# Key/value weight folding in the prologue: half of the chunks move their base-weight addition from the TensorEngine to VectorE, ScalarE and GpSimd

A Trainium2 kernel in raw Bass, reviewed for correctness before it was run.

## The reference

~~~python
import numpy as np
import jax
import jax.numpy as jnp
def _softmax(x, axis=-1):
    return jax.nn.softmax(x, axis=axis)
def _gelu(x):
    return jax.nn.gelu(x, approximate=True)
def _silu(x):
    return jax.nn.silu(x)
def _sigmoid(x):
    return jax.nn.sigmoid(x)
def _layernorm(x, axis=-1, eps=1e-05):
    m = jnp.mean(x, axis=axis, keepdims=True)
    v = jnp.var(x, axis=axis, keepdims=True)
    return (x - m) / jnp.sqrt(v + eps)
def _scatter_add(tgt, idx, src, axis=0):
    return tgt.at[idx].add(src)
def _segment_sum(src, seg, n):
    return jax.ops.segment_sum(src, seg, n)
kernel_name = 'mk_xattn_seq_d1_seqx_r4_582dd6'
def setup_inputs(seed: int=0):
    np.random.seed(seed)
    _w = jnp.asarray
    def _rec_inputs():
        import jax
        import jax.numpy as jnp
        _rk = jax.random.key(seed)
        x = -0.0003929 + 0.9999 * jax.random.normal(jax.random.fold_in(_rk, 1), (8, 256, 1024), jnp.float32)
        _lenS = 256 - jax.random.randint(jax.random.fold_in(_rk, 7), (8,), 0, max(1, 256 // 4) + 1, jnp.int32)
        _lenS2 = 256 - jax.random.randint(jax.random.fold_in(_rk, 8), (8,), 0, max(1, 256 // 4) + 1, jnp.int32)
        _ctx_4096P = jax.random.normal(jax.random.fold_in(_rk, 11), (8, 16, 1024), jnp.float32)
        _ctx_4096c = jax.random.dirichlet(jax.random.fold_in(_rk, 511), 0.3 * jnp.ones((16,), jnp.float32), (8, 256))
        _ctx_4096t = jnp.einsum('bsk,bkd->bsd', _ctx_4096c, _ctx_4096P)
        _ctx_4096t = _ctx_4096t * jax.lax.rsqrt(jnp.mean(jnp.square(_ctx_4096t)) + 1e-12) * 0.953939
        ctx_4096 = 2.81802e-05 + 1.00001 * (_ctx_4096t + 0.3 * jax.random.normal(jax.random.fold_in(_rk, 611), (8, 256, 1024), jnp.float32))
        return (x, ctx_4096)
    x, ctx_4096 = _rec_inputs()
    def _L0_xattn_setup():
        import jax, jax.numpy as jnp
        import numpy as np
        H = 1024
        NH = 32
        NKV = 8
        HD = H // NH
        R = 16
        SCALING = 32.0 / 16.0
        def _lora_linear(x, W, A, B):
            return x @ W + SCALING * (x @ A @ B)
        key = jax.random.key(seed)
        ks = jax.random.split(key, 16)
        d = {'hidden_states': jax.random.normal(ks[0], (4, 256, H), jnp.float32), 'traces': jax.random.normal(ks[1], (4, 256, H), jnp.float32), 'Wq': jax.random.normal(ks[2], (H, H), jnp.float32) * 0.02, 'Aq': jax.random.normal(ks[3], (H, R), jnp.float32) * 0.02, 'Bq': jax.random.normal(ks[4], (R, H), jnp.float32) * 0.02, 'Wk': jax.random.normal(ks[5], (H, NKV * HD), jnp.float32) * 0.02, 'Ak': jax.random.normal(ks[6], (H, R), jnp.float32) * 0.02, 'Bk': jax.random.normal(ks[7], (R, NKV * HD), jnp.float32) * 0.02, 'Wv': jax.random.normal(ks[8], (H, NKV * HD), jnp.float32) * 0.02, 'Av': jax.random.normal(ks[9], (H, R), jnp.float32) * 0.02, 'Bv': jax.random.normal(ks[10], (R, NKV * HD), jnp.float32) * 0.02, 'Wo': jax.random.normal(ks[11], (H, H), jnp.float32) * 0.02, 'Ao': jax.random.normal(ks[12], (H, R), jnp.float32) * 0.02, 'Bo': jax.random.normal(ks[13], (R, H), jnp.float32) * 0.02}
        return d
    _L0_xattn_all = _L0_xattn_setup()
    _L0_xattn_in = {k: v for k, v in _L0_xattn_all.items() if k in ('Wq', 'Aq', 'Bq', 'Wk', 'Ak', 'Bk', 'Wv', 'Av', 'Bv', 'Wo', 'Ao', 'Bo')}
    del _L0_xattn_all
    return {'x': x, 'ctx_4096': ctx_4096, 'L0_xattn_Wq': _L0_xattn_in['Wq'], 'L0_xattn_Aq': _L0_xattn_in['Aq'], 'L0_xattn_Bq': _L0_xattn_in['Bq'], 'L0_xattn_Wk': _L0_xattn_in['Wk'], 'L0_xattn_Ak': _L0_xattn_in['Ak'], 'L0_xattn_Bk': _L0_xattn_in['Bk'], 'L0_xattn_Wv': _L0_xattn_in['Wv'], 'L0_xattn_Av': _L0_xattn_in['Av'], 'L0_xattn_Bv': _L0_xattn_in['Bv'], 'L0_xattn_Wo': _L0_xattn_in['Wo'], 'L0_xattn_Ao': _L0_xattn_in['Ao'], 'L0_xattn_Bo': _L0_xattn_in['Bo']}
def reference(x, ctx_4096, L0_xattn_Wq, L0_xattn_Aq, L0_xattn_Bq, L0_xattn_Wk, L0_xattn_Ak, L0_xattn_Bk, L0_xattn_Wv, L0_xattn_Av, L0_xattn_Bv, L0_xattn_Wo, L0_xattn_Ao, L0_xattn_Bo):
    import jax
    import jax.numpy as jnp
    def _L0_xattn_ref(hidden_states, traces, Wq, Aq, Bq, Wk, Ak, Bk, Wv, Av, Bv, Wo, Ao, Bo):
        import jax, jax.numpy as jnp
        import numpy as np
        H = 1024
        NH = 32
        NKV = 8
        HD = H // NH
        R = 16
        SCALING = 32.0 / 16.0
        def _lora_linear(x, W, A, B):
            return x @ W + SCALING * (x @ A @ B)
        bsz, q_len, _ = hidden_states.shape
        t_len = traces.shape[1]
        groups = NH // NKV
        q = _lora_linear(hidden_states, Wq, Aq, Bq).reshape(bsz, q_len, NH, HD)
        q = jnp.transpose(q, (0, 2, 1, 3))
        k = _lora_linear(traces, Wk, Ak, Bk).reshape(bsz, t_len, NKV, HD)
        v = _lora_linear(traces, Wv, Av, Bv).reshape(bsz, t_len, NKV, HD)
        k = jnp.transpose(k, (0, 2, 1, 3))
        v = jnp.transpose(v, (0, 2, 1, 3))
        k = jnp.repeat(k, groups, axis=1)
        v = jnp.repeat(v, groups, axis=1)
        scores = jnp.einsum('bhqd,bhtd->bhqt', q, k) / jnp.sqrt(jnp.asarray(HD, q.dtype))
        attn = jax.nn.softmax(scores, axis=-1)
        context = jnp.einsum('bhqt,bhtd->bhqd', attn, v)
        context = jnp.transpose(context, (0, 2, 1, 3)).reshape(bsz, q_len, H)
        out = _lora_linear(context, Wo, Ao, Bo)
        return hidden_states + out
    x = _L0_xattn_ref(x, ctx_4096, L0_xattn_Wq, L0_xattn_Aq, L0_xattn_Bq, L0_xattn_Wk, L0_xattn_Ak, L0_xattn_Bk, L0_xattn_Wv, L0_xattn_Av, L0_xattn_Bv, L0_xattn_Wo, L0_xattn_Ao, L0_xattn_Bo)
    return x
_drawn_inputs = setup_inputs
def setup_inputs(seed=0):
    import zlib
    import numpy as np
    out = dict(_drawn_inputs(seed))
    spreads = {}
    factors = {'L0_xattn_Aq': 8.0, 'L0_xattn_Bq': 8.0, 'L0_xattn_Ak': 8.0, 'L0_xattn_Bk': 8.0}
    for name, (base, spread) in spreads.items():
        noise = np.random.default_rng([zlib.crc32(name.encode()), seed]).standard_normal(out[name].shape)
        drawn = base * np.exp(spread * noise) if base else spread * noise
        out[name] = jnp.asarray(drawn.astype(out[name].dtype))
    for name, factor in factors.items():
        out[name] = (out[name] * factor).astype(out[name].dtype)
    return out
~~~

## The kernel before

This version passed the check below.

Parts that the change does not touch are left out, as marked.

~~~python
from contextlib import ExitStack
import concourse.bass as bass
from concourse import mybir
P = 128
NB = 8
S = 256
D = 1024
KT = D // P
HD = 32
NG = 8
GH = 4
KV = NG * HD
R = 4
LORA_SCALE = 2.0
SCORE_SCALE = float(HD) ** -0.5
SLOTS = 4 * NG
AHEAD = 4
RING = 4
M_ROWS = 8
TURN = 1
LORA_O_SLOTS = (18, 19, 20, 22, 23, 24, 26, 27, 28)
SPLIT_SLOTS = ((3, 7, 8, 11), (3, 8, 12, 16))
LOW_SLOTS = (15, 16, 18, 19)
FIRST_SPLIT = (29, 30, 31, 32)
KM = 3 * HD + M_ROWS
FIRST = 3
GROUP_MM = 3 * KT
FILL = 9
DMA = 16
F32 = mybir.dt.float32
F32R = mybir.dt.float32r
ALU = mybir.AluOpType
ACT = mybir.ActivationFunctionType
AXIS = mybir.AxisListType.X
PROLOGUE = [("k", 0, 0), ("k", 1, 0), ("q", 0, 0), ("v", 0, 0), ("q", 1, 0), ("q", 2, 0),
            ("q", 3, 0), ("v", 1, 0)]
PRO_V = 3
PRO_Q = (2, 4, 5, 6)
BODY = [("q", 4, 0), ("q", 5, 0), ("q", 6, 0), ("q", 7, 0), ("k", 0, 1), ("k", 1, 1),
        ("q", 0, 1), ("q", 1, 1), ("q", 2, 1), ("q", 3, 1), ("v", 0, 1), ("v", 1, 1)]
LAST = [g for g in BODY if g[2] == 0]
PRO = len(PROLOGUE)
PER = len(BODY)
SPLITS_PER = sum(g[0] != "v" for g in BODY)
SPLITS_PRO = sum(g[0] != "v" for g in PROLOGUE)
assert PER * GROUP_MM == SLOTS * FILL
FOLD_KV, FOLD_Q, FOLD_O = 0, KT, 3 * KT
FOLDS = 5 * KT
WARM_UP = 32
FOLD_SLOTS = (4, 5, 8, 9, 12, 13, 16, 17) + tuple(range(20, 28))
LAST_FILL = 6
OUT_SLOT = 18
OUT_STEPS = (2, 2, 5, 5, 5, 5, 5, 5, 5, 5, 4, 6, 6, 6, 6, 6, 6, 6, 6)
assert sum(OUT_STEPS) == 4 * GROUP_MM
OUT_ROWS = (24, 29, 33, 37)
EARLY, EARLY_FILL = 6, 7
PRODUCTS = (("A11", "B11", 0), ("S4", "B22", 1), ("S2", "T2", 6), ("A12", "B21", 7), ("S3", "T3", 2),
            ("S1", "T1", 3), ("A22", "T4", 4))
P1, P3, P6, P2, P7, P5, P4 = range(7)
ADDED = ("S1", "S2", "S4", "S3")
T1_SLOTS = (30, 30, 31, 31, 33, 33, 34, 34, 35, 36, 36, 37)
WEAVE = (((),) + ((("v", 3),),) * 3 + ((("q", 3),),) * 3 + ((("q", 6),),)
         + ((("q", 9),), (("v", 9),), (("v", 6), ("n", 3)), (("n", 9),), (("n", 9),), (("n", 9),), (("n", 9),), (("n", 9),)))
W_RING = 10
KV_ROWS, Q_ROWS = 96, 80
SUM_RING = 4
def xattn(nc, xt, ct, xn, wq, wkv, wo, akv, bkv, aq, bq, a4o, b4o, out):
    with ExitStack() as ctx:
        def sb(name, shape, dt):
            return ctx.enter_context(nc.sbuf_tensor(name, shape, dt))
        def sem(name):
            return ctx.enter_context(nc.semaphore(name))
        w_hl = [sb("w_hi", [P, KT, D], F32R), sb("w_lo", [P, KT, D], F32R)]
        wkv_both = sb("wkv_both", [P, 2, KT, 2 * KV], F32R)
        x_both = sb("x_both", [P, 2, KT, S], F32R)
        c_both = sb("c_both", [P, 2, KT, S], F32R)
        wkv_hl, x_hl, c_hl = ([t[:, i] for i in range(2)] for t in (wkv_both, x_both, c_both))
        raw = sb("raw", [P, 4, 2 * S], F32)
        q_stage = sb("q_stage", [P, 2, 2, S], F32R)
        k_stage = sb("k_stage", [P, 2, 2, S], F32R)
        q_stack = sb("q_stack", [P, RING, GH, S], F32R)
        k_stack = sb("k_stack", [P, NG, S], F32R)
        v_new = sb("v_new", [P, 2, KV], F32)
        v_sb = sb("v_sb", [P, 2, KV], F32)
        stage = sb("stage", [P, 2 * D], F32)
        lora_o_sb = sb("lora_o", [P, 2, D], F32R)
        probs_t = sb("probs_t", [P, 2, 2, GH, S], F32)
        neg_max = sb("neg_max", [P, 2, 2 * GH], F32)
        max_parts = sb("max_parts", [P, 2, HD], F32)
        ones = sb("ones", [P, 2 * GH], F32)
        head_mask = sb("head_mask", [P, GH], F32)
        sums = sb("sums", [P, 2, 2 * GH], F32)
        turned_sb = sb("turned_sb", [P, 2, S], F32)
        scales = sb("scales", [P, 2, S], F32)
        ctx_stage = sb("ctx_stage", [P, 2, S], F32)
        ident = sb("ident", [P, P], F32)
        half_ident = sb("half_ident", [P, P], F32)
        w_sum = sb("w_sum", [P, SUM_RING, 512], F32)
        p1_copy = sb("p1_copy", [P, 512], F32)
        pt_flat = probs_t[:].rearrange("p a b c d -> p (a b c d)")
        w_raw = [pt_flat[:, 512 * i:512 * (i + 1)] for i in range(8)] + [
            stage[:, D + 512 * i:D + 512 * (i + 1)] for i in range(2)]
        w_raw_o = [stage[:, 512 * i:512 * (i + 1)] for i in range(4)] + [raw[:, i, :] for i in range(4)]
        def rows_of(tile, rows):
            return tile[0:rows].rearrange("p a b -> p (a b)")
        stack_a = [rows_of(q_stack[:, 0], KV_ROWS), rows_of(q_stack[:, 2], Q_ROWS)]
        stack_b = [rows_of(k_stack[:, 0:2], KV_ROWS), rows_of(q_stack[:, 3], Q_ROWS)]
        a_raw = [[rows_of(t, rows) for t in pair] for pair, rows in (((v_new, v_sb), KV_ROWS), ((ctx_stage, turned_sb), Q_ROWS))]
        b_raw = [rows_of(scales, KV_ROWS), stage[0:Q_ROWS, 0:D]]
        lora_o = [lora_o_sb[:, i, :] for i in range(2)]
        ctx_raw = [w_hl[0][:, 4 * i:4 * i + 4, 0:512].bitcast(F32) for i in range(2)]
        o_parts = (c_hl, x_hl)
        form_room = [q_stack[:, i].rearrange("p a b -> p (a b)") for i in range(4)] + [
            k_stack[:, 4 * i:4 * i + 4].rearrange("p a b -> p (a b)") for i in range(2)] + [
            q_stage[:].rearrange("p a b c -> p (a b c)")]
        added_room = dict(zip(ADDED, [t[:].rearrange("p a b -> p (a b)") for t in (v_new, v_sb, ctx_stage, scales)]))
        wo_forms = {"B11": [t[:, 0:4, :] for t in wkv_hl], "B21": [t[:, 4:8, :] for t in wkv_hl],
                    "B12": [t[:, 0:4, 512:1024] for t in w_hl], "B22": [t[:, 4:8, 512:1024] for t in w_hl],
                    "T1": [t[:].rearrange("p (a b) n -> p a (b n)", b=2) for t in c_hl],
                    "T2": [t[:, 0:4, 512:1024] for t in w_hl],
                    "T3": [w_hl[1][:, 4 * i:4 * i + 4, 0:512] for i in range(2)],
# ... lines 122 to 129 left out
        banks = ctx.enter_context(nc.psum_tensor("banks", [P, 8, 512], F32))
# ... lines 131 to 134 left out
        q_dram = nc.dram_tensor("q_parts", [4, 2, P, S], F32, kind="Internal").ap()
        k_dram = nc.dram_tensor("k_parts", [2, 2, P, S], F32, kind="Internal").ap()
        r_dram = nc.dram_tensor("r_rows", [2, GH, S], F32, kind="Internal").ap()
        ctx_dram = nc.dram_tensor("context", [NB, NG, P, S], F32, kind="Internal").ap()
# ... lines 139 to 164 left out
        w_lo_dve = sem("w_lo_dve")
        w_lo_pool = sem("w_lo_pool")
        c_hi_done = sem("c_hi_done")
        c_ready = sem("c_ready")
        x_hi_done = sem("x_hi_done")
        x_ready = sem("x_ready")
# ... lines 171 to 188 left out
        v_moved = sem("v_moved")
        ctx_mm = sem("ctx_mm")
        ctx_done = sem("ctx_done")
        form_added = sem("form_added")
        form_hi = sem("form_hi")
        form_lo = sem("form_lo")
        t_step = sem("t_step")
        t_hi = sem("t_hi")
        t_lo = sem("t_lo")
        product_mm = sem("product_mm")
        copied = sem("copied")
        rows_added = sem("rows_added")
        p3_added = sem("p3_added")
        u_done = sem("u_done")
        first_hi = sem("first_hi")
        o_ready = sem("o_ready")
        o_mm = sem("o_mm")
        o_out = sem("o_out")
        block = ctx.enter_context(nc.Block())
        def score_bank(s):
            return score_banks[s % SLOTS % 30 % 3]
        def bank_freed(s):
            i = s % SLOTS
            return s - (2 if i < 2 else 5 if i == 2 else 3) + 1
        def split_number(i, n):
            return n * SPLITS_PER + (SPLITS_PRO + sum(g[0] != "v" for g in BODY[:i]))
        def end_slot(i, last=False):
            return FIRST + (GROUP_MM * (i + 1) - 1) // (LAST_FILL if last else FILL)
        def fold_tile(f):
            base = FOLD_Q if f < FOLD_O else FOLD_O
            return (f - base) % KT, (f - base) // KT
        def w_raw_of(f):
            return w_raw[f % W_RING] if f < FOLD_O else w_raw_o[f % 4 + 4 * (f >= FOLD_O + KT)]
        def lora_o_ready(engine):
            engine.wait_ge(lora_ready, 2)
            engine.wait_ge(lora_b_ready, 4)
        def w_landed(f):
            if f < FOLD_O:
                return w_in[f % W_RING], DMA * (f // W_RING + 1)
            return wo_in[f % 4], DMA * ((f - FOLD_O) // 4 + 1)
        def pe_adds(f):
            return f < FOLD_Q or f in (FOLD_Q + 1, FOLD_Q + 3, FOLD_Q + 5, FOLD_Q + 7, FOLD_Q + 8, FOLD_Q + 12)
        def sums_to(f):
            return sum(not pe_adds(i) for i in range(f + 1))
        def adds_to(f):
            return sum(pe_adds(i) for i in range(f + 1))
        def sum_of(f):
            return w_sum[:, (sums_to(f) - 1) % SUM_RING, :]
        def lows_done(engine, f):
            engine.wait_ge(w_lo_dve, adds_to(f))
            if sums_to(f):
                engine.wait_ge(w_lo_pool, sums_to(f))
        def fold_bank(f):
            return banks[:, f % 4, :] if f < FOLD_O else proj_bank[f - FOLD_O not in (2, 3, 6, 7)]
        def w_piece(f, part):
            if f < FOLD_Q:
                return wkv_hl[part][:, f, :]
            kt, half = fold_tile(f)
            if f >= FOLD_O:
                return wo_piece(part, kt, half)
            return w_hl[part][:, kt, 512 * half:512 * (half + 1)]
        def wo_piece(part, kt, half):
            return w_hl[part][:, kt, 512:1024] if half else wkv_hl[part][:, kt, :]
        def fold_chunks(s):
            return [FOLD_O + FOLD_SLOTS.index(s)] if s in FOLD_SLOTS else []
        def out_group(s):
            i = s - OUT_SLOT
            return range(sum(OUT_STEPS[:i]), sum(OUT_STEPS[:i + 1])) if 0 <= i < len(OUT_STEPS) else ()
        def first_out_bank(j):
            return proj_bank[j == 2]
        def out_bank(n):
            return banks[:, 2 + n, :]
        def product_bank(p):
            return banks[:, PRODUCTS[p][2], :]
        def products_to(v, p):
            return 7 * (v - 2) + p + 1
        def quarter(raw_tile, name):
            i, j = int(name[1]) - 1, int(name[2]) - 1
            return raw_tile.rearrange("p a (h n) -> p a h n", h=2)[:, 2 * j:2 * j + 2, :, P * i:P * (i + 1)]
        def form_source(v, p):
            name = PRODUCTS[p][0]
            if name[0] == "A":
                return quarter(ctx_raw[v % 2], name)
# ... lines 272 to 278 left out
        def need(engine, semaphore, value):
            if not isinstance(value, int) or value > 0:
                engine.wait_ge(semaphore, value)
        @block.sync
        def _(sp):
            def wait(semaphore, value):
                sp.wait_ge(semaphore, value)
                if not isinstance(value, int):
                    sp.sem_inc(sp_waits, 1)
            def load_inputs(src, b, j):
                sp.dma_start(raw[:, j, :], src[b, :, 2 * S * j:2 * S * (j + 1)]).then_inc(raw_in[j], DMA)
            def load_w(f):
# ... lines 291 to 296 left out
                if before >= (0 if f < FOLD_O else FOLD_O):
                    if pe_adds(before):
                        wait(fold_mm, before + 1)
                    elif FOLD_O <= before < FOLD_O + KT:
                        wait(w_hi_done, before + 1)
                    else:
                        wait(w_summed, sums_to(before))
                sp.dma_start(w_raw_of(f), src).then_inc(w_landed(f)[0], DMA)
            def stack_q(g, fills_of_stage, st_before):
                wait(q_stored[g % 2], fills_of_stage * DMA)
                if not isinstance(st_before, int) or st_before > 0:
                    wait(st_mm, st_before)
                for r, part in enumerate((0, 1, 0)):
# ... lines 310 to 323 left out
            def stack_k(m, fills, st_before):
                wait(k_stored[m], fills * DMA)
                if not isinstance(st_before, int) or st_before > 0:
                    wait(st_mm, st_before)
                for r, part in enumerate((0, 0, 1)):
# ... lines 329 to 342 left out
            for j in range(4):
                wait(c_ready, j + 1)
                load_inputs(xt, 0, j)
            for f in range(FOLD_Q + 4, FOLD_Q + KT + 2):
# ... lines 347 to 366 left out
            wait(fold_mm, FOLD_Q + KT + 3)
            wait(w_summed, sums_to(FOLD_Q + KT + 3))
            sp.dma_start(stage[:, 0:D], a4o).then_inc(lora_in[2], DMA)
            sp.dma_start(stage[:, D:2 * D], b4o).then_inc(lora_in[2], DMA)
# ... lines 371 to 381 left out
            def body(b, first, last):
# ... lines 383 to 392 left out
                def load_x(*chunks):
                    for j in chunks:
                        wait(c_ready, b * 4 + (j + 5))
                        load_inputs(xt, b + 1, j)
                def put_rows(g):
# ... lines 398 to 406 left out
                def send(i):
                    kind, g, _ = BODY[i] if not last else LAST[i]
                    if kind == "q":
                        send_q(g, group0 + (i + 1))
# ... lines 411 to 472 left out
            def last_body(b, fills, st0, put_rows, spread, store_ctx, send):
# ... lines 474 to 476 left out
                def first_loads(*chunks):
                    for j in chunks:
                        wait(c_ready, b * 4 + (j + 5))
                        load_w(FOLD_O + KT + j)
                spread(-1)
# ... lines 482 to 562 left out
            for n, (h, half) in enumerate(((0, 0), (1, 1), (0, 1), (1, 0))):
                cols = slice(512 * half, 512 * (half + 1))
                wait(o_out, 4 * (NB - 1) + n + 1)
                sp.dma_start(out[NB - 1, P * h:P * (h + 1), cols], out_rows[h][:, cols]).then_inc(out_stored[h], DMA)
            for h in range(2):
                wait(out_stored[h], DMA * (NB + 2))
        @block.gpsimd
        def _(pool):
            for i, (tile, value) in enumerate(((ident, 1.0), (half_ident, 0.5))):
                nc.gpsimd.memset(tile[:], 0.0).then_inc(ident_zero, 1)
                pool.wait_ge(ident_zero, i + 1)
                nc.gpsimd.affine_select(out=tile[:], in_=tile[:], compare_op=ALU.not_equal, fill=value,
                                        base=0, pattern=[[-1, P]],
                                        channel_multiplier=1).then_inc(ident_ready, 1)
            def w_low(f):
                pool.wait_ge(w_hi_done, f + 1)
                nc.gpsimd.tensor_tensor(w_piece(f, 1), sum_of(f), w_piece(f, 0),
                                        ALU.subtract).then_inc(w_lo_pool, 1)
            def stack_lows(n):
                rows = slice(32, KV_ROWS - 32) if n == 0 else slice(32, 48)
                b_rows = slice(64, KV_ROWS) if n == 0 else slice(64, Q_ROWS)
                pool.wait_ge(stack_hi_act, 2 * n + 1)
                nc.gpsimd.tensor_tensor(stack_b[n][b_rows], b_raw[n][b_rows], stack_b[n][b_rows],
                                        ALU.subtract).then_inc(stack_lo_pool, 1)
                pool.wait_ge(stack_lo_pool, 2 * n + 1)
                pool.wait_ge(stack_hi_act, 2 * n + 2)
                nc.gpsimd.tensor_tensor(stack_a[n][rows, 512:], a_raw[n][1][rows], stack_a[n][rows, 512:],
                                        ALU.subtract).then_inc(stack_lo_pool, 1)
                pool.wait_ge(stack_lo_pool, 2 * n + 2)
            nc.gpsimd.memset(max_parts[:], 0.0).then_inc(consts_ready, 1)
            nc.gpsimd.memset(ones[:], 1.0).then_inc(consts_ready, 1)
            nc.gpsimd.memset(head_mask[:], 0.0).then_inc(consts_zero, 1)
            for i in range(2):
                pool.wait_ge(consts_zero, i + 1)
                nc.gpsimd.affine_select(out=head_mask[:], in_=head_mask[:], compare_op=ALU.not_equal,
                                        fill=1.0, base=-(3 * HD + GH * i), pattern=[[-1, GH]],
                                        channel_multiplier=1).then_inc(consts_ready if i else consts_zero, 1)
            pool.wait_ge(consts_ready, 3)
            nc.gpsimd.memset(k_stack[3 * HD:KM].bitcast(F32), -1.0).then_inc(consts_ready, 1)
            pool.wait_ge(consts_ready, 4)
            stack_lows(0)
            stack_lows(1)
            for f in range(FOLD_Q, FOLD_O):
                if not pe_adds(f):
                    w_low(f)
            pool.wait_ge(w_lo_pool, sums_to(FOLD_O - 1))
            def input_high(parts, j, fills, hi_done, hi_count):
                hi = parts[0][:, 2 * j:2 * j + 2, :].rearrange("p a b -> p (a b)")
                pool.wait_ge(raw_in[j], fills * DMA)
                nc.gpsimd.tensor_tensor(hi, raw[:, j, :], ones[:, 0:1].broadcast_to([P, 2 * S]),
                                        ALU.mult).then_inc(hi_done, 1)
                pool.wait_ge(hi_done, hi_count)
            def next_high(b, j):
                input_high(x_hl, j, b * 2 + 4, x_hi_done, b * 4 + (j + 5))
            def input_split(parts, j, fills, hi_done, hi_count, ready):
                cols = [t[:, 2 * j:2 * j + 2, :].rearrange("p a b -> p (a b)") for t in parts]
                input_high(parts, j, fills, hi_done, hi_count)
                nc.gpsimd.tensor_tensor(cols[1], raw[:, j, :], cols[0], ALU.subtract).then_inc(ready, 1)
                pool.wait_ge(ready, hi_count)
            def build_stack_o(step):
                o_a, o_b, a_dst, b_dst = stage[:, 0:D], stage[:, D:2 * D], *lora_o
                if step == 0:
                    pool.wait_ge(lora_in[2], DMA * 2)
                if step < 3:
                    raw_part, part, i = ((o_b, b_dst, step), (o_b, b_dst, step), (o_a, a_dst, 0))[step]
                    cols = slice(512 * i, 512 * (i + 1))
                    nc.gpsimd.tensor_tensor(part[:, cols], raw_part[:, cols], ones[:, 0:1].broadcast_to([P, 2 * S]),
                                            ALU.mult).then_inc(lora_o_part, 1)
                    pool.wait_ge(lora_o_part, step + 1)
                    if step == 2:
                        pool.wait_ge(lora_hi_act, 1)
                else:
                    kind, i = divmod(step - 3, 2)
                    rows = (slice(32, 64), slice(96, 128), slice(64, 128))[kind]
                    raw_part, part = (o_b, b_dst) if kind < 2 else (o_a, a_dst)
                    cols = slice(512 * i, 512 * (i + 1))
                    nc.gpsimd.tensor_tensor(part[rows, cols], raw_part[rows, cols], part[rows, cols], ALU.subtract
                                            ).then_inc(lora_b_ready if kind < 2 else lora_ready, 1)
                    pool.wait_ge(*((lora_b_ready, step - 2) if kind < 2 else (lora_ready, step - 6)))
            def place_max(b, u, hp):
                rows, heads = slice(3 * HD, KM), slice(2 * hp, 2 * hp + 2)
                if hp == 0:
                    pool.wait_ge(turned_out, b * NG + (u + 1))
# ... lines 646 to 650 left out
            def slot(b, s, first, last):
                u, c = divmod(s, 4)
                if s == 14 and not last:
                    pool.wait_ge(proj_mm, b * PER + (PRO + BODY.index(("q", 7, 0)) + 1))
                    next_high(b, 0)
                if c == TURN and u >= 0 and not (last and u >= NG):
                    for hp in range(2):
                        place_max(b, u, hp)
                if last:
                    for f in fold_chunks(s - 1):
                        w_low(f)
                        pool.wait_ge(w_lo_pool, sums_to(f))
                if s in SPLIT_SLOTS[last]:
                    j = SPLIT_SLOTS[last].index(s)
                    if j == 0:
                        pool.wait_ge(proj_mm, b * PER + PRO)
                    input_split(c_hl, j, b * 2 + 3, c_hi_done, b * 4 + (j + 5), c_ready)
                if s == 5:
                    pool.wait_ge(proj_out, b * PER + PRO)
                    need(pool, ctx_mm, b * NG)
                    nc.gpsimd.tensor_tensor(v_sb[:], v_new[:], ones[:, 0:2].unsqueeze(2).broadcast_to([P, 2, KV]), ALU.mult).then_inc(v_moved, 1)
                    pool.wait_ge(v_moved, b + 1)
                if 14 < s < 18 and not last:
                    next_high(b, s - 14)
                if first and s in LORA_O_SLOTS:
# ... lines 676 to 713 left out
        def _(act):
# ... lines 715 to 718 left out
            def w_high(f):
                if pe_adds(f):
                    act.wait_ge(fold_mm, f + 1)
                    nc.scalar.activation(w_piece(f, 0), fold_bank(f), ACT.Copy,
                                         scale=LORA_SCALE).then_inc(w_hi_done, 1)
                else:
                    act.wait_ge(w_summed, sums_to(f))
                    nc.scalar.activation(w_piece(f, 0), sum_of(f), ACT.Copy).then_inc(w_hi_done, 1)
            def proj_high(kind, i, bank, group_id, stored):
                act.wait_ge(proj_mm, group_id + 1)
                if kind == "q":
                    if stored is not None:
                        act.wait_ge(q_stored[i % 2], stored)
                    nc.scalar.activation(q_stage[:, i % 2, 0, :], proj_bank[bank][:, 0:S],
                                         ACT.Copy).then_inc(proj_hi, 1)
                else:
                    if stored is not None:
                        act.wait_ge(k_stored[i], stored)
                    nc.scalar.activation(k_stage[:, i, 0, :], proj_bank[bank][:, 0:S],
# ... lines 738 to 770 left out
            for f in range(FOLD_Q):
                w_high(f)
                if 2 <= f < 6:
                    high(c_hl, f - 2, c_hi_done, 1)
            build_stack(1)
            proj_high("k", 0, 0, 0, None)
# ... lines 777 to 791 left out
            def slot(b, s, first, last):
                u, c = divmod(s, 4)
                if last:
                    proj_highs(b, s, last)
                if not (first and u < 1) and not (last and u > NG):
                    exp_turned(b, u - 1, c)
                if not last and (s > FIRST or s == FIRST and not first):
                    proj_highs(b, s, last)
                if s + AHEAD > 0 and not (last and s + AHEAD - 1 >= SLOTS):
                    exps(b, s + AHEAD - 1)
                if first and s == 0:
# ... lines 803 to 862 left out
        def _(dve):
            def build_stack(n):
# ... lines 865 to 868 left out
                nc.vector.tensor_tensor(stack_a[n][rows, 0:512], a_raw[n][0][rows], stack_a[n][rows, 0:512],
                                        ALU.subtract).then_inc(stack_lo_dve, 1)
            def w_total(f):
                dve.wait_ge(fold_mm, f + 1)
                dve.wait_ge(*w_landed(f))
                if sums_to(f) > SUM_RING:
                    dve.wait_ge(w_lo_pool, sums_to(f) - SUM_RING)
                nc.vector.scalar_tensor_tensor(
                    out=sum_of(f), in0=fold_bank(f), scalar=LORA_SCALE, in1=w_raw_of(f),
                    op0=ALU.mult, op1=ALU.add).then_inc(w_summed, 1)
            def wo_high(f):
                nc.vector.scalar_tensor_tensor(
                    out=w_piece(f, 0), in0=fold_bank(f), scalar=LORA_SCALE, in1=w_raw_of(f),
                    op0=ALU.mult, op1=ALU.add).then_inc(w_hi_done, 1)
            def w_low(f):
                dve.wait_ge(w_hi_done, f + 1)
                nc.vector.scalar_tensor_tensor(
# ... lines 886 to 931 left out
                both = neg_max[:, u % 2, :].rearrange("p (a h) -> p a h", a=2)
                hi, lo = (max_parts[:, :, GH * i:GH * (i + 1)] for i in range(2))
                dve.wait_ge(max_done, b * SLOTS + (4 * u + 4))
                nc.vector.tensor_copy(hi.bitcast(F32R), both).then_inc(max_hi, 1)
                dve.wait_ge(max_hi, b * NG + (u + 1))
                nc.vector.tensor_tensor(lo, both, hi, ALU.subtract).then_inc(max_split, 1)
                dve.wait_ge(max_split, b * NG + (u + 1))
            def turn_max(b, u):
                need(dve, rsum_done, b * NG + u)
                need(dve, max_placed, b * (2 * NG) + 2 * (u - 1))
                need(dve, r_stored[(u + 1) % 2], b * (4 * DMA) + DMA * ((u - 3) // 2 + 1))
                for i in range(P // HD):
                    rows = turned_sb[3 * HD:P, u % 2].rearrange("p (a m) -> p a m", a=2)
                    last = nc.vector.transpose(rows[:, :, HD * i:HD * (i + 1)], max_parts[HD * i:HD * (i + 1)])
                last.then_inc(turned_out, 1)
            def reciprocal(b, u):
                dve.wait_ge(exp_done, b * SLOTS + (4 * u + 4))
                dve.wait_ge(turned_out, b * NG + (u + 1))
                nc.vector.reciprocal(max_parts[:, :, M_ROWS:M_ROWS + GH],
                                     sums[:, u % 2, :].rearrange("p (a h) -> p a h", a=2)).then_inc(rsum_done, 1)
            def normalize(b, u):
                dve.wait_ge(r_spread[u % 2], b * (4 * DMA) + DMA * (u // 2 + 2))
                dve.wait_ge(ctx_mm, b * NG + (u + 1))
                dve.wait_ge(ctx_stored[u % 2], b * (4 * DMA) + DMA * (u // 2 + 1))
                nc.vector.tensor_tensor(ctx_stage[:, u % 2, :], ctx_bank, scales[:, u % 2, :],
                                        ALU.mult).then_inc(ctx_done, 1)
            def input_low(parts, j, hi_done, ready, count):
                cols = [t[:, 2 * j:2 * j + 2, :].rearrange("p a b -> p (a b)") for t in parts]
                dve.wait_ge(hi_done, count)
                nc.vector.tensor_tensor(cols[1], raw[:, j, :], cols[0], ALU.subtract).then_inc(ready, 1)
            def w_pairs(*pairs):
                for f in pairs:
                    if not pe_adds(f):
                        w_total(f)
                    w_total(f + 1)
                    if pe_adds(f):
                        w_low(f)
            def early_q_low(g):
                narrow_low("q", g, PRO_Q[g] % 2, PRO_Q[g], 3 + g, None)
            dve.sem_inc(proj_part, PRO)
            build_stack(0)
            for f in range(FOLD_Q):
                w_low(f)
                if 2 <= f < 6:
                    input_low(c_hl, f - 2, c_hi_done, c_ready, f - 1)
            build_stack(1)
            narrow_low("k", 0, 0, 0, 1, None)
            def x_low(j):
                input_low(x_hl, j, x_hi_done, x_ready, j + 1)
            x_low(0)
            x_low(1)
            narrow_low("k", 1, 1, 1, 2, None)
            w_total(FOLD_Q)
            w_total(FOLD_Q + 2)
            x_low(2)
            w_low(FOLD_Q + 1)
            w_total(FOLD_Q + 4)
            x_low(3)
            w_low(FOLD_Q + 3)
            w_total(FOLD_Q + 6)
            w_low(FOLD_Q + 5)
            w_low(FOLD_Q + 7)
            w_low(FOLD_Q + 8)
            early_q_low(0)
            w_total(FOLD_Q + 9)
            w_pairs(FOLD_Q + 10)
            narrow_low("v", 0, PRO_V % 2, PRO_V, None, 0)
            w_pairs(FOLD_Q + 12)
            early_q_low(1)
            w_pairs(FOLD_Q + 14)
            early_q_low(2)
            dve.wait_ge(consts_ready, 4)
            def proj_lows(b, s, last):
                for i, (kind, gi, nxt) in enumerate(LAST if last else BODY):
                    if end_slot(i, last) + 1 == s:
                        (narrow_low if last else proj_low)(
                                 kind, gi, i % 2, b * PER + (PRO + i),
                                 split_number(i + 1, b) if kind != "v" and not last else
                                 b * SPLITS_PER + (SPLITS_PRO + i + 1),
                                 b + 1)
            def first_rows(j):
                half, qh = divmod(j, 2)
                cols = slice(512 * half, 512 * (half + 1))
                dve.wait_ge(rows_in[qh], DMA)
                dve.wait_ge(o_mm, j + 1)
                nc.vector.tensor_tensor(x_rows[qh][:, cols], first_out_bank(j), x_rows[qh][:, cols],
# ... lines 1018 to 1022 left out
            def t1_piece(n):
                op, kt = divmod(n, 4)
                if op == 0:
                    if kt == 0:
                        dve.wait_ge(w_lo_pool, sums_to(FOLDS - 1))
                    nc.vector.tensor_tensor(t3_raw[:, kt, :], wo_forms["B12"][0][:, kt, :].bitcast(F32),
                                            wo_forms["B12"][1][:, kt, :].bitcast(F32), ALU.add).then_inc(t_step, 1)
# ... lines 1030 to 1050 left out
            def slot(b, s, first, last):
                u, c = divmod(s, 4)
                if last:
                    if s in OUT_ROWS:
                        first_rows(OUT_ROWS.index(s))
                if s + AHEAD > 0 and not (last and s + AHEAD - 1 >= SLOTS):
                    row_max(b, s + AHEAD - 1)
                if last:
                    proj_lows(b, s, last)
                here = u >= 0 and not (last and u >= NG)
                if c == 0 and here:
                    split_max(b, u)
                if c == 0 and u >= 0 and not (last and u > NG):
                    turn_max(b, u)
                if last:
                    for f in fold_chunks(s):
                        w_total(f)
                        if f < FOLD_O + KT:
                            wo_high(f)
                if c == 3 and here:
                    reciprocal(b, u)
                if c == 3 and not (first and u < 2):
                    normalize(b, u - 2)
                if last:
# ... lines 1075 to 1083 left out
                if s == FIRST:
                    (narrow_low if first else proj_low)("v", 1, 1, b * PER + (PRO - 1), None, b)
                if not last:
                    proj_lows(b, s, last)
                    if s in LOW_SLOTS:
                        j = LOW_SLOTS.index(s)
                        input_low(x_hl, j, x_hi_done, x_ready, b * 4 + (j + 5))
            for s in range(-AHEAD, FIRST + SLOTS):
                slot(0, s, True, False)
# ... lines 1093 to 1174 left out
        def _(pe):
            def fold_mms(f):
                before = f - (4 if f < FOLD_O else 1)
                if before >= (0 if f < FOLD_O else FOLD_O):
                    if pe_adds(before):
                        pe.wait_ge(w_lo_dve, adds_to(before))
                    elif FOLD_O <= before < FOLD_O + KT:
                        pe.wait_ge(w_hi_done, before + 1)
                    else:
                        pe.wait_ge(w_summed, sums_to(before))
                bank = fold_bank(f)
                if pe_adds(f):
                    pe.wait_ge(*w_landed(f))
                if f < FOLD_Q:
                    a, b = stack_a[0][:, P * f:P * (f + 1)], stack_b[0]
                else:
                    kt, half = fold_tile(f)
                    a, b = (stack_a[1], stack_b[1]) if f < FOLD_O else lora_o
                    a, b = a[:, P * kt:P * (kt + 1)], b[:, 512 * half:512 * (half + 1)]
                if pe_adds(f):
                    nc.tensor.matmul(bank, half_ident[:], w_raw_of(f), start=True, stop=False)
                last = nc.tensor.matmul(bank, a, b, start=not pe_adds(f), stop=True)
                last.then_inc(fold_mm, 1)
            def narrow_step(kind, i, bank, k):
# ... lines 1199 to 1202 left out
                elif kind == "k":
                    still, moving = wkv_hl[w_part][:, kt, P * i:P * (i + 1)], c_hl[t_part][:, kt, :]
                else:
                    still, moving = c_hl[t_part][:, kt, P * i:P * (i + 1)], wkv_hl[w_part][:, kt, KV:2 * KV]
                mm = nc.tensor.matmul(proj_bank[bank][:, 0:S], still, moving, start=(k == 0), stop=(k == GROUP_MM - 1))
                if k == GROUP_MM - 1:
                    mm.then_inc(proj_mm, 1)
            def group_step(kind, i, bank, k):
                kt, piece = divmod(k, 3)
                narrow, wide = (0, 2) if kt == KT - 1 else (2, 0)
                if piece not in (narrow, wide):
                    return
                part = int(piece == narrow)
# ... lines 1216 to 1219 left out
                else:
                    still, moving = c_hl[part][:, kt, P * i:P * (i + 1)], wkv_both
                cols = slice(KV, 2 * KV) if kind == "v" else slice(0, S)
                if piece == narrow:
# ... lines 1224 to 1229 left out
            def inputs_ready(kind, i, k, batches):
                if i == 0 and kind in "qk" and k % 6 == 0:
                    pe.wait_ge(x_ready if kind == "q" else c_ready, batches * 4 + (k // 6 + 1))
            def scores(b, s):
                u, c = divmod(s, 4)
# ... lines 1235 to 1315 left out
            def slot(b, s, first, last):
                u, c = divmod(s, 4)
                if last:
                    for f in fold_chunks(s):
# ... lines 1320 to 1323 left out
                        fold_mms(f)
                if not (first and u < 1) and not (last and u > NG):
                    scores_t(b, u - 1, c)
                if s < FIRST:
# ... lines 1328 to 1333 left out
                for k in todo:
# ... lines 1335 to 1345 left out
                    if nx:
                        inputs_ready(kind, i, step, b + 1)
                    (narrow_step if last or s < FIRST else group_step)(kind, i, j % 2, step)
                if c == 0 and not (first and u < 2):
                    context(b, u - 2)
                if not (last and s + AHEAD >= SLOTS):
                    scores(b, s + AHEAD)
                if last:
                    for step in out_group(s):
                        j, k = divmod(step, GROUP_MM)
                        half, qh = divmod(j, 2)
                        if step == 0:
                            pe.wait_ge(c_ready, 4 * NB + 4)
                            pe.wait_ge(w_hi_done, FOLD_O + KT)
                        if k == 0 and j == 1:
                            pe.wait_ge(o_out, 1)
                        if k == 0 and j == 2:
                            pe.wait_ge(w_summed, sums_to(FOLDS - 1))
                        if k == 0 and j == 3:
                            pe.wait_ge(o_out, 2)
# ... lines 1366 to 1403 left out
def kernel(**inputs):
# ... lines 1405 to 1443 left out
    args = [nc.dram_tensor(n, a.shape, mybir.dt.from_np(a.dtype), kind="ExternalInput").ap()
            for n, a in arrays.items()]
    out = nc.dram_tensor("out", (NB, S, D), F32, kind="ExternalOutput").ap()
# ... lines 1447 to 1450 left out
~~~

## The change

The prologue folds the LoRA product into the key/value weights in eight 512-column chunks and splits each result into a high and a low float32r part. Until now TensorE added the raw weight of every such chunk with an extra fp32 matmul against `half_ident`. The change keeps that for the chunks in `KV_ADDS`. The odd chunks take the path that many query chunks already use: VectorE forms the sum in `w_sum`, ScalarE rounds the high part and GpSimd subtracts to get the low part. The VectorE and GpSimd programs are reordered so that the extra work interleaves with the remaining lows and the context split.

~~~diff
--- before.py
+++ after.py
@@ -63,8 +63,9 @@
          + ((("q", 9),), (("v", 9),), (("v", 6), ("n", 3)), (("n", 9),), (("n", 9),), (("n", 9),), (("n", 9),), (("n", 9),)))
 W_RING = 10
 KV_ROWS, Q_ROWS = 96, 80
 SUM_RING = 4
+KV_ADDS = (0, 2, 4, 6)
 def xattn(nc, xt, ct, xn, wq, wkv, wo, akv, bkv, aq, bq, a4o, b4o, out):
     with ExitStack() as ctx:
         def sb(name, shape, dt):
             return ctx.enter_context(nc.sbuf_tensor(name, shape, dt))
@@ -226,9 +227,9 @@
             if f < FOLD_O:
                 return w_in[f % W_RING], DMA * (f // W_RING + 1)
             return wo_in[f % 4], DMA * ((f - FOLD_O) // 4 + 1)
         def pe_adds(f):
-            return f < FOLD_Q or f in (FOLD_Q + 1, FOLD_Q + 3, FOLD_Q + 5, FOLD_Q + 7, FOLD_Q + 8, FOLD_Q + 12)
+            return f in KV_ADDS or f in (FOLD_Q + 1, FOLD_Q + 3, FOLD_Q + 5, FOLD_Q + 7, FOLD_Q + 8, FOLD_Q + 12)
         def sums_to(f):
             return sum(not pe_adds(i) for i in range(f + 1))
         def adds_to(f):
             return sum(pe_adds(i) for i in range(f + 1))
@@ -600,8 +601,12 @@
             pool.wait_ge(consts_ready, 3)
             nc.gpsimd.memset(k_stack[3 * HD:KM].bitcast(F32), -1.0).then_inc(consts_ready, 1)
             pool.wait_ge(consts_ready, 4)
             stack_lows(0)
+            for f in range(FOLD_Q):
+                if not pe_adds(f):
+                    w_low(f)
+            pool.wait_ge(w_lo_pool, sums_to(FOLD_Q - 1))
             stack_lows(1)
             for f in range(FOLD_Q, FOLD_O):
                 if not pe_adds(f):
                     w_low(f)
@@ -969,12 +974,14 @@
             def early_q_low(g):
                 narrow_low("q", g, PRO_Q[g] % 2, PRO_Q[g], 3 + g, None)
             dve.sem_inc(proj_part, PRO)
             build_stack(0)
-            for f in range(FOLD_Q):
+            for f in range(0, FOLD_Q, 2):
+                w_total(f + 1)
                 w_low(f)
-                if 2 <= f < 6:
-                    input_low(c_hl, f - 2, c_hi_done, c_ready, f - 1)
+                if f >= 4:
+                    for j in (f - 4, f - 3):
+                        input_low(c_hl, j, c_hi_done, c_ready, j + 1)
             build_stack(1)
             narrow_low("k", 0, 0, 0, 1, None)
             def x_low(j):
                 input_low(x_hl, j, x_hi_done, x_ready, j + 1)
~~~

## The check

The check is the build for the chip, then a run in the instruction-level simulator with its race detector on. The run must end, and the outputs must be finite and agree with the reference within bounds. The ways it can end:

A. it passes
B. a data race: two accesses to the same memory (SBUF, PSUM or DRAM) that nothing orders, a PSUM bank conflict among them
C. a semaphore race: a wait that different increments can meet, or an increment or clear that is not ordered with a wait and can change what the wait sees
D. deadlock or hang: instructions wait on each other for ever, whether the build finds the cycle, the simulator stops, or the run times out
E. NaN or inf turns up in an output or on the way
F. wrong values: finite, but they differ from the reference by more than the check allows
G. a read of memory that was never written or still holds another tile's data, or an access out of bounds
H. the build refuses the kernel: no space, an operand or instruction that the hardware rules do not allow, or a check of the builder such as low-precision accumulation
I. the chip stops the program with an error

## The review, before the run

**Counts.** With `FOLD_Q = 8`, `adds_to(7)` falls from 8 to 4 and `sums_to(7)` rises from 0 to 4. Every visible wait on `w_lo_dve`, `w_summed` or `w_lo_pool` goes through these helpers, so the thresholds move with the increments. VectorE makes four `w_lo_dve` increments (0, 2, 4, 6) and four `w_summed` increments (1, 3, 5, 7). GpSimd makes four `w_lo_pool` increments for the same odd chunks.

**Sum ring.** `sum_of(f)` uses `(sums_to(f) - 1) % SUM_RING`. Adding four sums leaves every later chunk in its old slot.
- KV chunks 1, 3, 5, 7 fill slots 0 to 3.
- Chunk 8 is sum 5 and reuses slot 0. `w_total` now takes `dve.wait_ge(w_lo_pool, sums_to(f) - SUM_RING)` with value 1, which is the GpSimd low of chunk 1.
- That low waited on `w_hi_done` 2, so ScalarE's read of the slot is covered too.
- Chunks 10, 12, 14 wait for 2, 3, 4. Chunk 17 is sum 9 and waits for 5, the low of chunk 8, as before.

**PSUM banks 0 to 3.** `fold_mms(4)` waits `w_lo_dve >= 1`, (5) `w_summed >= 1`, (6) `w_lo_dve >= 2`, (7) `w_summed >= 2`. Chunks 8 to 11 continue with 3, 3, 4, 4. On an odd chunk only VectorE reads the bank, so `w_summed` is enough. On an even chunk ScalarE reads first and VectorE's `w_low` waits `w_hi_done`. No two engines meet in a bank.

**Raw weights.** Odd chunks are now read by VectorE, and `w_total` waits on `w_landed(f)`. The reload of that slot (chunks 11, 13, 15, 17) takes the `w_summed` branch in `load_w`. `w_in[f % 10]` therefore cannot receive its second 16 before the first wait has passed.

**Deadlock on the folds.** VectorE runs total 1, low 0, total 3, low 2, total 5, low 4, c0, c1, total 7, low 6, c2, c3.
- Totals 1 and 3 need only the first four folds, which have no bank wait.
- Total 5 needs fold 5, which needs low 0 and total 1, both earlier.
- Total 7 needs fold 7, which needs total 3; fold 6 needs low 2.
- ScalarE's `w_high(f)` for odd f waits on a total that VectorE issues before the following even low.
- c0 and c1 need ScalarE `high` calls placed after chunks 2 and 3. c2 and c3 need those after chunks 4 and 5, and total 5 precedes them.

**GpSimd order.** The new lows sit between `stack_lows(0)` and `stack_lows(1)`. The latter waits for ScalarE's `build_stack(1)`, which follows `w_high(7)`, so nothing later is needed first. The self-wait on `w_lo_pool >= 4` counts four issued increments.

**Consumers of the low parts.** `lows_done` waits on both semaphores, and its `if sums_to(f)` guard only makes sense if it was already called for KV chunks. After the change it gives `w_lo_dve >= 4` and `w_lo_pool >= 4` at chunk 7, which imply all the highs.

**Context split.** `input_low` still runs j = 0 to 3 in order with counts j + 1, so `c_ready` keeps its meaning. It only comes later.

**Shapes and numerics.** Each `w_piece` is [128, 512], like a `w_sum` slot. `start=not pe_adds(f)` starts the accumulation on the only matmul of an odd chunk. `2 * AB + W` in fp32 equals the former `2 * (AB + W/2)` up to rounding. GpSimd touches SBUF only.

**Least trust.** TensorE's prologue is left out of the listing. A literal `w_lo_dve` threshold of 8 there would be wrong. So would key steps that demand `c_ready >= 3` before fold 7 is issued, because c2 now follows total 7. The existence of `lows_done` and the consistent use of the helpers make a literal threshold unlikely.

Chances: A 87%, B 4%, C 1%, D 5%, E 0.5%, F 1%, G 1%, H 0.4%, I 0.1%.

Forecast: A

## The result

The version passed the check. It also gave the right result on a Trainium2 chip.

## An earlier try

An earlier version of this change failed with a data race:

~~~text
RaceCondition: Serialization hazard (Pool instruction with Q7 core 4 reading SBUF partitions 64-79 then Pool instruction with Q7 core 0 reading SBUF partitions 64-79): the earlier instruction is Pool instruction #21 and engine Pool is only synchronized with Pool instructions through #17 when the current instruction issues; two Q7 cores both reading, or both writing, the same 16 SBUF partitions at the same time can corrupt data and hang the Pool engine (seen on trn2 hardware). Make the Pool engine wait for the earlier instruction's completion before it issues the current one.
Earlier instruction:
I-1391 :  PL TensorTensor wait:S[w_hi_done]>=8 out=[dt.float32r@wkv_both_set+7680:[[8192, 128], [1, 512]]] in=[dt.float32@w_sum_set+1536:[[2048, 128], [1, 512]], dt.float32r@wkv_both_set+3584:[[8192, 128], [1, 512]]] op=AluOpType.subtract  update:S[w_lo_pool]++1
Current instruction:
I-1393 :  PL TensorTensor wait:S[stack_hi_act]>=3 out=[dt.float32r@q_stack_set+265216:[[4096, 16], [1, 1024]]] in=[dt.float32@stage_set+131072:[[2048, 16], [1, 1024]], dt.float32r@q_stack_set+265216:[[4096, 16], [1, 1024]]] op=AluOpType.subtract  update:S[stack_lo_pool]++1
~~~

From that version to this one:

~~~diff
--- before.py
+++ after.py
@@ -599,18 +599,19 @@
                                         fill=1.0, base=-(3 * HD + GH * i), pattern=[[-1, GH]],
                                         channel_multiplier=1).then_inc(consts_ready if i else consts_zero, 1)
             pool.wait_ge(consts_ready, 3)
             nc.gpsimd.memset(k_stack[3 * HD:KM].bitcast(F32), -1.0).then_inc(consts_ready, 1)
             pool.wait_ge(consts_ready, 4)
             stack_lows(0)
             for f in range(FOLD_Q):
                 if not pe_adds(f):
                     w_low(f)
+            pool.wait_ge(w_lo_pool, sums_to(FOLD_Q - 1))
             stack_lows(1)
             for f in range(FOLD_Q, FOLD_O):
                 if not pe_adds(f):
                     w_low(f)
             pool.wait_ge(w_lo_pool, sums_to(FOLD_O - 1))
             def input_high(parts, j, fills, hi_done, hi_count):
                 hi = parts[0][:, 2 * j:2 * j + 2, :].rearrange("p a b -> p (a b)")
                 pool.wait_ge(raw_in[j], fills * DMA)
                 nc.gpsimd.tensor_tensor(hi, raw[:, j, :], ones[:, 0:1].broadcast_to([P, 2 * S]),
~~~

## Which parts matter

Each of these was run through the same check:

- the change without its part at lines 230 to 230 (from `return f < FOLD_Q or f in (FOLD_Q + 1, FOLD_Q + 3, FOLD_Q + 5, FOLD_Q `) of the kernel before: failed with a data race ("PsumBankConflict: PSUM bank conflict (core 0): DVE READ(banks) and the earlier Activation READ(banks) both use PSUM bank 1, partitions 0-31, and nothing orders them: the earlier instruction is Activation instruction #4 and engine DVE is only synchronized with Activation instructions through #1. Two engines may not access one 2048-byte PSUM bank within the same 32-partition quadrant at the same time, reads included and whether or not their bytes overlap (here partitions 0-127 on Activation and 0-127 on DVE): the bank is one single-ported RAM per partition")
- the change without its part at lines 604 to 604 (from `stack_lows(1)`) of the kernel before: deadlocked ("DeadlockException: Deadlock detected! / simulate(): machine quiescent with 37 timeline(s) still parked — deadlock: /   core 0 I-1391: parked on SemWait { wait: SyncWait { sync_type: semaphore, id: 152, ant_name: Some("w_hi_done"), wait_mode: sem_ge_imm, wait_value: Some(9), wait_reg: None }, receive_overhead_ns: 35 }")

## Why

**GpSimd against itself.** The earlier try decides this one. It had the new loop of lows but no wait behind it, and it failed with a serialization hazard.

- The earlier instruction in that report waits `w_hi_done >= 8`. Since `w_low(f)` waits `w_hi_done, f + 1`, it is the low of chunk 7, on 128 partitions.
- The current one waits `stack_hi_act >= 3`, which is `2 * n + 1` for n = 1. It is the first subtraction of `stack_lows(1)`, on 16 partitions.
- The report has Q7 core 4 reading partitions 64-79 for the first and core 0 reading the same partitions for the second. The operands share no bytes: one reads `w_sum` and `wkv_both`, the other `stage` and `q_stack`. The clash is over partitions between cores.

The `stack_hi_act` wait could not help. It follows ScalarE's `w_high(7)`, which the low of chunk 7 needs before it starts, so it says nothing about that low having finished.

The added `pool.wait_ge(w_lo_pool, sums_to(FOLD_Q - 1))` does say so. `sums_to(7)` is 4, and only the lows of chunks 1, 3, 5 and 7 have been issued by then.

The other borders were already closed. `stack_lows` ends with `pool.wait_ge(stack_lo_pool, 2 * n + 2)`. Within each of the two prologue loops, neighbouring lows all cover 128 partitions; in the passing version they wait on `w_hi_done` but have no wait on `w_lo_pool` between them.

**PSUM banks 0 to 3.** `pe_adds` chooses who reads a fold bank.

- For an even chunk ScalarE reads it, and VectorE's `w_low` comes after `dve.wait_ge(w_hi_done, f + 1)`.
- For an odd chunk ScalarE takes the `else` branch and reads `sum_of(f)`, so only VectorE reads the bank.

The run with the old `pe_adds` shows what happens when the two disagree. ScalarE still reads the banks of odd chunks, while VectorE's new `w_total(f + 1)` reads them on the same `fold_mm` count. The report is a conflict of the two reads in bank 1, which `f % 4` gives to chunks 1 and 5.

TensorE reuses a bank behind `w_lo_dve` or `w_summed`, chosen by the same `pe_adds(before)`. That gives 1, 1, 2, 2 for chunks 4 to 7.

**The `w_sum` ring and its counts.** The four new sums fill slots 0 to 3. Chunk 8 is then the fifth sum, and `w_total` waits `w_lo_pool >= 1` before it reuses slot 0.

The run without the GpSimd part shows that these four increments carry weight. In code order, GpSimd passes `stack_lows(1)` and parks at the low of chunk 8, `w_hi_done >= 9`.

- ScalarE's `w_high(8)` needs `w_summed >= 5`.
- The fifth sum is VectorE's `w_total(8)`, which stands after the two `narrow_low("k", ...)` calls and waits `w_lo_pool >= 1`.
- With the KV lows gone, the first increment of `w_lo_pool` would come from the parked low itself.

Any TensorE step held by `lows_done` for chunk 1 or later would be stuck on the same semaphore. The message prints one of 37 parked timelines, so it does not settle whether VectorE had reached `w_total(8)` or stopped earlier.

**VectorE order.** Folds 4 and 5 need low 0 and total 1, which precede total 5; folds 6 and 7 need low 2 and total 3, which precede total 7. Total 5 precedes `input_low` for j = 0. ScalarE's order of `w_high` and `high(c_hl, f - 2)` meets this without a cycle, and the passing run agrees. The change without its VectorE part was not run, nor was one without the ring guard.

**Numbers.** `2 * AB + W` replaces the matmul with `half_ident` and a later doubling. The outputs agree within bounds; how the error moved is not shown.

## On a chip

The version also gave the right result on a Trainium2 chip, so its arithmetic is confirmed there, but one right run does not prove that no ordering is missing. That two Q7 cores on the same 16 partitions can corrupt data or hang the engine rests on the tool message, which says it was seen on hardware; the Trainium skill's GPSIMD Engine Reference also says that consecutive Pool instructions are no barrier between the cores. Whether the change saves time on the chip is not shown.

## The review in hindsight

The forecast was right. It rested mainly on following `pe_adds` through the printed helpers, with numbers for the bank waits and the ring; the two runs with a part left out fail where those counts and bank owners stop agreeing.

One real flaw is in the GpSimd paragraph: "The self-wait on `w_lo_pool >= 4` counts four issued increments." It checks only that the wait can end and never asks what the wait is for. The earlier try shows that line is what keeps the kernel free of the reported race. The code hinted at it: `stack_lows` waits on its own semaphore after each subtraction, and it works on part of the partitions where `w_low` works on all 128.

The place named as least trusted, TensorE's prologue, caused no failure.

## What to carry to other kernels

When work is added to the GpSimd stream, check each border where the partition range changes and look for a wait on the earlier Pool instruction's own semaphore. Disjoint bytes do not order one Q7 core after another, nor does a wait on another engine that has not itself waited for the earlier Pool instruction to finish. When a predicate moves items from one path to another, confirm that every engine's loop agrees with it: a stale predicate put two engines on one PSUM bank, and a missing consumer left the count of `w_lo_pool` short and deadlocked the kernel.
